# A change to a kernel

A Trainium2 kernel in raw Bass for eight cores. Each change is traced through the code before it is run; then its result is given, and at the end why.

## The inputs

From the reference program:

~~~python
kernel_name = 'mk_recurrent_d1_jaxref_4096_6a0637'
def setup_inputs(seed: int = 0):
    np.random.seed(seed)
    _w = jnp.asarray
    def _L0_attn_setup():
        import math
        import jax, jax.numpy as jnp
        import numpy as np
        B, T, E = (2, 2048, 4096)
        H, HKV = (32, 8)
        DH = E // H
        G = H // HKV
        ROPE_THETA = 500000.0
        ROPE_FACTOR = 32.0
        HI_FREQ_FACTOR = 4.0
        LO_FREQ_FACTOR = 1.0
        ORIG_CTX = 8192
        def _rope_cos_sin(t_len):
            inv_freq = 1.0 / ROPE_THETA ** (jnp.arange(0, DH, 2, dtype=jnp.float32) / DH)
            wavelen = 2.0 * math.pi / inv_freq
            cut_lo = ORIG_CTX / HI_FREQ_FACTOR
            cut_hi = ORIG_CTX / LO_FREQ_FACTOR
            inv_freq = jnp.where(wavelen > cut_hi, inv_freq / ROPE_FACTOR, inv_freq)
            smooth = (ORIG_CTX / wavelen - LO_FREQ_FACTOR) / (HI_FREQ_FACTOR - LO_FREQ_FACTOR)
            smoothed = (1.0 - smooth) * inv_freq / ROPE_FACTOR + smooth * inv_freq
            is_medium = ~(wavelen < cut_hi) & ~(wavelen > cut_lo)
            inv_freq = jnp.where(is_medium, smoothed, inv_freq)
            pos = jnp.arange(t_len, dtype=jnp.float32)
            freqs = pos[:, None] * inv_freq[None, :]
            emb = jnp.concatenate([freqs, freqs], axis=-1)
            return (jnp.cos(emb), jnp.sin(emb))
        def _rotate_half(x):
            x1, x2 = jnp.split(x, 2, axis=-1)
            return jnp.concatenate([-x2, x1], axis=-1)
        key = jax.random.key(seed)
        kx, kq, kk, kv, ko = jax.random.split(key, 5)
        w = lambda k, shape: jax.random.normal(k, shape, jnp.float32) * 0.02
        return {'x': jax.random.normal(kx, (B, T, E), jnp.float32), 'Wq': w(kq, (E, E)), 'Wk': w(kk, (HKV * DH, E)), 'Wv': w(kv, (HKV * DH, E)), 'Wo': w(ko, (E, E))}
    _L0_attn_in = _L0_attn_setup()
    def _L0_ffn_setup():
        import jax, jax.numpy as jnp
        import numpy as np
        ALPHA = 32
        R = 16
        SCALING = ALPHA / R
        key = jax.random.key(seed)
        k1, k2, k3, k4 = jax.random.split(key, 4)
        B_, S, D = (4, 2048, 4096)
        H, r, O = (8, R, 4096)
        x = jax.random.normal(k1, (B_, S, D), dtype=jnp.float32)
        A = jax.random.normal(k2, (H, r, D), dtype=jnp.float32) * 0.02
        Bm = jax.random.normal(k3, (H, O, r), dtype=jnp.float32) * 0.02
        Wr = jax.random.normal(k4, (H, D), dtype=jnp.float32) * 0.02
        br = jnp.zeros((H,), dtype=jnp.float32)
        return {'x': x, 'A': A, 'B': Bm, 'Wr': Wr, 'br': br}
    _L0_ffn_in = _L0_ffn_setup()
    _d = {
        "L0_attn_x": _L0_attn_in["x"],
        "L0_attn_Wq": _L0_attn_in["Wq"],
        "L0_attn_Wk": _L0_attn_in["Wk"],
        "L0_attn_Wv": _L0_attn_in["Wv"],
        "L0_attn_Wo": _L0_attn_in["Wo"],
        "L0_ffn_A": _L0_ffn_in["A"],
        "L0_ffn_B": _L0_ffn_in["B"],
        "L0_ffn_Wr": _L0_ffn_in["Wr"],
        "L0_ffn_br": _L0_ffn_in["br"],
    }
    _x0 = _d["L0_attn_x"]
    _d["L0_attn_x"] = jax.random.normal(jax.random.fold_in(jax.random.key(seed), 1), (8, 2048, 4096), dtype=_x0.dtype)
    del _x0
    return _d
~~~

## The kernel

This version passes the check below. Parts that the changes do not touch are left out, as marked.

~~~python
import math
import numpy as np
from contextlib import ExitStack
import concourse.bass as bass
import concourse.mybir as mybir
from concourse.bass_utils import run_bass_kernel_spmd
F32 = mybir.dt.float32
BF16 = mybir.dt.bfloat16
AF = mybir.ActivationFunctionType
ALU = mybir.AluOpType
AX = mybir.AxisListType
ISQ = 1.0 / math.sqrt(128.0)
LN_EPS = 1e-5
MASKED = -1.0e30
T, E, HKV, GQ = 2048, 4096, 8, 4
NH = HKV * GQ
NEC, TBL, TCH = E // 128, T // 128, T // 512
NSTEP = 16 * NH
LAG = 3
XS = 7
RING = 12
NPR = 7
GROUP_SLICES = (
    [[("Q", 4 * h + 1), ("K", h + 1), ("Q", 4 * h + 2), ("V", h + 1), ("Q", 4 * h + 3), ("Q", 4 * h + 4)]
     for h in range(HKV - 1)]
    + [[("Q", 29), ("Q", 30), ("Q", 31)]]
)
FIRST = 3
SLICES = [("K", 0), ("V", 0), ("A", 0)] + [s for g in GROUP_SLICES for s in g]
NSL = len(SLICES)
LAST_ROW = 50
def piece_table():
    out, base = [], FIRST * 128
    for g, slices in enumerate(GROUP_SLICES):
        chunks = 4 * len(slices)
        halves = 2 * (LAST_ROW if g == HKV - 1 else 64)
        w = [0.0]
        for i in range(halves):
            w.append(w[-1] + 1.0)
        ends = []
        for k in range(1, chunks):
            at = min(range(3, halves - 4, 4), key=lambda i: abs(w[i] / w[-1] - k / chunks))
            ends.append(max(at, ends[-1] + 4 if ends else 3))
        limit = halves - 4 - (halves - 4 - 3) % 4
        for k in range(chunks - 2, -1, -1):
            ends[k] = min(ends[k], limit)
            limit = ends[k] - 4
        ends.append(halves)
        lo = 0
        for k, hi in enumerate(ends):
            for i in range(lo, hi):
                a = round(32 * (w[i] - w[lo]) / (w[hi] - w[lo]))
                b = round(32 * (w[i + 1] - w[lo]) / (w[hi] - w[lo]))
                out.append((base + 32 * k + a, base + 32 * k + b))
            lo = hi
        for i in range(halves, 128):
            out.append((base + 32 * chunks, base + 32 * chunks))
        base += 32 * chunks
    return out
PIECES = piece_table()
ENDS = [[] for _ in range(NSTEP + LAG + 4)]
MIDDLE = {}
USED = {}
for _hs, (_a, _b) in enumerate(PIECES):
    for _m in range(_a, _b):
        if _m % 32 == 31:
            ENDS[_hs // 2].append(_m // 32)
            MIDDLE[_m // 32] = _hs % 2 == 0
        if _m % 128 >= 96 and _m % 4 == 3:
            USED[8 * (_m // 128) + (_m % 32) // 4] = _hs // 2
IN_EIGHTHS = 12
BEFORE = 28
LOADS = [[] for _ in range(NSTEP + LAG + 4)]
for _e in range(BEFORE, 8 * NSL):
    LOADS[max(USED.get(_e - RING, 0), 0)].append(_e)
def unit(s, b):
    hg, r = divmod(s, 16)
    return 24 * hg + (r if r < 8 else 8 + 2 * (r - 8)) + b
def units(s):
    return 1 if s % 16 < 8 else 2
def unit_cols(s, b):
    n = (s % 16 + 1) * 128
    return min(n - 1024 * b, 1024)
NU = 24 * NH
def pv_of(step):
    s0 = step - LAG
    if s0 < 0 or s0 >= NSTEP or s0 % 2 == 0:
        return None
    return s0 // 2
def pvs_before(step):
    return max(0, min(step - LAG, NSTEP) // 2)
def open_chunk(step):
    hs = 2 * step + 1
    if hs >= len(PIECES) or PIECES[hs][0] >= 128 * NSL:
        return None
    return PIECES[hs][0] // 32
def pv_bank(k):
    ci = open_chunk(2 * k + 1 + LAG)
    return k % 2 if ci is None else 1 - ci % 2
def chunk_name(ci):
    kind, i = SLICES[ci // 4]
    return kind, 4 * i + ci % 4
EVENTS = []
for _tc in range(4):
    EVENTS += [("K", _tc), ("Q", _tc)]
EVENTS += [chunk_name(_ci) for _ci in range(4, 4 * NSL) if chunk_name(_ci)[0] != "A"]
EVI = {n: i for i, n in enumerate(EVENTS)}
ROPED, TURNED = {}, {}
for _n in EVENTS:
    if _n[0] == "V":
        TURNED[_n] = ("d_vt%d" % (EVI[_n] % 2), 16 * (len(TURNED) // 2 + 1))
    else:
        ROPED[_n] = len(ROPED) + 1
FIRST8 = [0, 1, 2, 4, 5, 6, 3, 7]
BANK8 = [2, 3, 4, 5, 6, 7, 0, 1]
ORDER = FIRST8 + list(range(8, 4 * NEC))
POS = {n: i for i, n in enumerate(ORDER)}
WBANK = [2, 3, 4, 5, 0, 1]
def w_bank(n):
    return BANK8[POS[n]] if n < 8 else WBANK[(n - 8) % 6]
def b_bank(n):
    return BANK8[POS[n]] if n < 8 else 6 + n % 2
def gt_slot(n):
    return POS[n] % 8
RELOADS = [[] for _ in range(NSTEP + 8)]
for _tc in range(4):
    for _i in range(4):
        _s = max(i for i in range(NSTEP) if 4 * NSL - 4 + _tc in ENDS[i]) + 1 + _i if _tc < 3 else NSTEP
        RELOADS[_s].append((_tc, _i))
RELOADS[NSTEP - 4].append((4, 0))
RELOADS[NSTEP].append((5, 0))
class Sems:
    NAMES = (
        "d_con d_x0 d_x1 d_x2 d_x3 d_x4 d_x5 d_x6 d_s0 d_s1 d_s2 d_s3 d_s4 d_s5 d_s6 d_s7 d_s8 d_s9 d_s10 d_s11 "
        "d_q0a d_q0b d_cs0 d_cs1 d_cs2 d_cs3 d_bc0 d_bc1 d_o00 d_o01 d_o02 d_o03 d_o10 d_o11 d_o12 d_o13 "
        "d_o20 d_o21 d_o22 d_o23 d_lows d_vt0 d_vt1 "
        "d_tr0 d_tr1 d_tr2 d_tr3 d_tr4 d_tr5 d_tr6 d_ctx0 d_ctx1 d_low d_xT0 d_xT1 d_xT2 d_xT3 "
        "d_in0 d_in1 d_in2 d_in3 d_in4 d_in5 d_in6 "
        "d_o0 d_o1 d_o2 d_o3 d_o4 d_o5 d_o6 d_o7 "
        "v_con v_bn v_agg v_rec v_nmr s_std s_aff g_aff t_tr s_xev t_wfree "
        "t_R s_lg t_r1 v_rmx s_rex v_rrc v_rsc t_r2 v_sc8 t_ex s_scE v_lows "
        "t_proj t_q0 s_evac v_rot v_rope t_S v_mx v_nb s_exp v_sum v_rcp v_rhi v_rlo g_diag t_pv v_rb v_ctx "
        "t_B s_silu t_W v_gate g_add"
    ).split()
    def __init__(self, ctx, nc):
        self.h = {n: ctx.enter_context(nc.semaphore(n)) for n in self.NAMES}
    def __getitem__(self, name):
        return self.h[name]
def build_nc():
    nc = bass.Bass("TRN2", target_bir_lowering=False)
    dtt = nc.dram_tensor
    x_tok = dtt("x_tok", [T, E], F32, kind="ExternalInput").ap()
    xT = dtt("xT", [E, T], F32, kind="ExternalInput").ap()
    wq = dtt("wq", [NH * 128, E], F32, kind="ExternalInput").ap()
# ... lines 155 to 170 left out
    with ExitStack() as ctx:
        sb, ps = nc.sbuf_tensor, nc.psum_tensor
        S = Sems(ctx, nc)
# ... lines 174 to 178 left out
        rsw = ctx.enter_context(sb("rsw", [128, 512], BF16))
        id_b = ctx.enter_context(sb("id_b", [128, 128], BF16))
        ones = ctx.enter_context(sb("ones", [128, 128], BF16))
        mask = ctx.enter_context(sb("mask", [128, 128], BF16))
        st = ctx.enter_context(sb("st", [128, 128], F32))
        rhi = ctx.enter_context(sb("rhi", [128, 8], BF16))
        cosb, sinb, lows = wreg[:, 6144:8192], wreg[:, 8192:10240], wreg[:, 8192:10240]
        bigv = big.rearrange("p (c t) -> p c t", t=T)
        with ExitStack() as c1:
            q0w = c1.enter_context(sb("q0w", [128, E], BF16))
            wr_b = c1.enter_context(sb("wr_b", [128, NEC * 8], BF16))
            id_f = c1.enter_context(sb("id_f", [128, 128], F32))
            ee_b = c1.enter_context(sb("ee_b", [8, 128], BF16))
            br_s = c1.enter_context(sb("br_s", [8, 1], F32))
            xb = [c1.enter_context(sb("xb%d" % i, [128, 1024], BF16)) for i in range(3)]
            with ExitStack() as c1x:
                xs = [c1x.enter_context(sb("xs%d" % i, [128, 1024], F32)) for i in range(XS)]
            lg = c1.enter_context(sb("lg", [8, 512], F32))
            rex = c1.enter_context(sb("rex", [128, 64], F32))
            sc8 = c1.enter_context(sb("sc8", [8, T], BF16))
            scE = [c1.enter_context(sb("scE%d" % i, [128, 512], F32)) for i in range(2)]
            lowc = c1.enter_context(sb("lowc", [128, T], BF16))
        with ExitStack() as c2:
            v0 = c2.enter_context(sb("v0", [128, T], BF16))
# ... lines 203 to 212 left out
            _v0 = c3.enter_context(sb("v0_again", [128, T], BF16))
            gt = [c3.enter_context(sb("gt%d" % i, [128, 512], F32)) for i in range(8)]
            w2 = c3.enter_context(sb("w2", [128, E], BF16))
            xt = [c3.enter_context(sb("xt%d" % i, [128, 512], F32)) for i in range(4)]
        kk, vv = [k0, k1], [v0, v1]
        ww = [wreg[:, 0:4096], wreg[:, 4096:8192], w2[:, 0:4096]]
        with ExitStack() as p1:
            tp = [p1.enter_context(ps("tp%d" % i, [128, 1024], BF16)) for i in range(3)]
            kacc = p1.enter_context(ps("kacc", [128, 512], F32))
            qacc = p1.enter_context(ps("qacc", [128, 512], F32))
            racc = p1.enter_context(ps("racc", [128, 512], F32))
            aux0 = p1.enter_context(ps("aux0", [128, 512], F32))
            aux1 = p1.enter_context(ps("aux1", [128, 512], F32))
        with ExitStack() as p2:
            pb = [p2.enter_context(ps("pb%d" % i, [128, 512], F32)) for i in range(2)]
            psS = p2.enter_context(ps("psS", [128, 6 * 512], F32))
        with ExitStack() as p3:
            pw = [p3.enter_context(ps("pw%d" % i, [128, 512], F32)) for i in range(8)]
        SB0 = (0, 53)
        C_EPS, C_RMX, C_RSM, C_RRC = 106, 108, 112, 116
        NM, NB, SM, RS, RC, RL = 0, 12, 24, 40, 48, 56
        def ring_dst(e):
            return wreg[:, (e % RING) * 512:(e % RING) * 512 + 512]
        def ring_w(sl, c):
            o = ((8 * sl + c // 4) % RING) * 512 + (c % 4) * 128
            return wreg[:, o:o + 128]
        def xnt(c, tc):
            return big[:, c * T + tc * 512:c * T + tc * 512 + 512]
        def bc_w(n):
            eb = n // 4
            src = k0 if eb < 16 else v0
            return src[:, eb % 16 * 128:eb % 16 * 128 + 128]
        def load_eighth(e, n):
            if n >= RING:
                sl, j = divmod(n - RING, 8)
                if j == 7:
                    e.wait_ge(S["t_proj"], 4 * sl + 4)
                else:
                    e.wait_ge(S["t_wfree"], 7 * sl + j + 1)
            kind, i = SLICES[n // 8]
            e.dma_start(out=ring_dst(n), in_=wsrc[kind][128 * i:128 * i + 128, 512 * (n % 8):512 * (n % 8) + 512]
                        ).then_inc(S["d_s%d" % (n % RING)], 16)
        def load_tables(e, tc):
            c = slice(512 * tc, 512 * tc + 512)
            e.dma_start(out=cosb[:, c], in_=cos_t[:, c]).then_inc(S["d_cs%d" % tc], 16)
            e.dma_start(out=sinb[:, c], in_=sin_t[:, c]).then_inc(S["d_cs%d" % tc], 16)
        def load_wo(e, eb, part):
            e.dma_start(out=ww[eb % 3][:, 1024 * part:1024 * part + 1024],
                        in_=wo[128 * eb:128 * eb + 128, 1024 * part:1024 * part + 1024]
                        ).then_inc(S["d_o%d%d" % (eb % 3, part)], 16)
        def head_q(s):
            hg, r = divmod(s, 16)
            o = ((4 * hg + r // 4) % 6) * 512 + (r % 4) * 128
            return qr[:, o:o + 128]
        def normalised(e, g):
            tb, q = divmod(g, 4)
            if q in (0, 3):
                e.wait_ge(S["s_aff"], 2 * tb + (1 if q == 0 else 2))
            else:
                e.wait_ge(S["g_aff"], 2 * tb + q)
        def attention_over(e):
            e.wait_ge(S["t_pv"], NSTEP // 2)
            e.wait_ge(S["v_ctx"], NSTEP // 2)
            e.wait_ge(S["d_ctx0"], 16 * NSTEP // 4)
            e.wait_ge(S["d_ctx1"], 16 * NSTEP // 4)
        def run_sync(e):
# ... lines 279 to 296 left out
            for s in range(NSTEP):
# ... lines 298 to 310 left out
                if s == 448 + LAST_ROW + 1:
                    e.wait_ge(S["v_rope"], len(ROPED))
                    e.wait_ge(S["d_low"], 16)
                    e.dma_start(out=lows, in_=lowd[:, :]).then_inc(S["d_lows"], 16)
# ... lines 315 to 321 left out
        def turn_v(e, name):
            h, tc = divmod(name[1], 4)
            e.wait_ge(S["s_evac"], EVI[name] + 1)
            if h >= 2 and tc == 0:
                e.wait_ge(S["t_pv"], 32 * (h - 1))
            e.dma_start_transpose(
                out=vv[h % 2].rearrange("p (j d) -> p j d", d=128)[:, 4 * tc:4 * tc + 4, :],
                in_=raw[EVI[name] % 2][:, :]).then_inc(S[TURNED[name][0]], 16)
        def run_vector(e):
            e.memset(ones[:], 1.0)
            e.memset(st[:, C_EPS:C_EPS + 1], LN_EPS).then_inc(S["v_con"], 1)
            e.wait_ge(S["d_con"], 80)
            e.tensor_copy(id_b[:], id_f[:]).then_inc(S["v_con"], 1)
            e.tensor_copy(wr_b[:], xs[5][:, 0:NEC * 8]).then_inc(S["v_con"], 1)
            e.tensor_copy(mask[:], xs[5][:, 512:640]).then_inc(S["v_con"], 1)
            e.tensor_copy(ee_b[:], xs[5][0:8, 256:384]).then_inc(S["v_con"], 1)
            def stats(tb, q):
                g, b0 = 4 * tb + q, SB0[tb % 2]
                e.wait_ge(S["d_x%d" % (g % XS)], 16 * (g // XS + 1))
                for i in range(2):
                    o = b0 + 12 * q + 6 * i
                    ins = e.bn_stats(st[:, o:o + 6], xs[g % XS][:, 512 * i:512 * i + 512])
                if q == 3:
                    ins.then_inc(S["v_bn"], 1)
            def rope(name):
                kind, n = name
                tc = n % 4
                src = raw[EVI[name] % 2]
                cs, sn = cosb[:, 512 * tc:512 * tc + 512], sinb[:, 512 * tc:512 * tc + 512]
                if kind == "K":
                    h = n // 4
                    dst = kk[h % 2][:, 512 * tc:512 * tc + 512]
                else:
                    dst = qr[:, n % 6 * 512:n % 6 * 512 + 512]
                e.wait_ge(S["s_evac"], EVI[name] + 1)
                if EVI[name] < 8:
                    e.wait_ge(S["d_cs%d" % tc], 32)
                if ROPED[name] > 1:
                    e.wait_ge(S["v_rope"], ROPED[name] - 1)
                e.tensor_tensor(rsw[0:64, :], src[64:128, :], sn[64:128, :], ALU.mult)
                e.tensor_tensor(rsw[64:128, :], src[0:64, :], sn[0:64, :], ALU.mult)
                if kind == "K" and h >= 2:
                    e.wait_ge(S["t_S"], 96 * (h - 1))
                if kind == "Q" and n >= 6:
                    s_old = 16 * ((n - 6) // 4) + 4 * ((n - 6) % 4) + 3
                    e.wait_ge(S["t_S"], unit(s_old, units(s_old) - 1) + 1)
                e.tensor_tensor(dst, src[:], cs, ALU.mult).then_inc(S["v_rot"], 1)
                e.wait_ge(S["v_rot"], ROPED[name])
                e.tensor_tensor(dst, dst, rsw[:], ALU.add).then_inc(S["v_rope"], 1)
            for tb in range(TBL):
                b0 = SB0[tb % 2]
# ... lines 373 to 376 left out
                stats(tb, 2)
                stats(tb, 3)
                e.wait_ge(S["v_bn"], tb + 1)
                e.bn_aggr(st[:, agg:agg + 2], st[:, b0:b0 + 48]).then_inc(S["v_agg"], 1)
                e.wait_ge(S["s_std"], tb + 1)
                e.reciprocal(st[:, rstd:rstd + 1], st[:, std:std + 1]).then_inc(S["v_rec"], 1)
                e.wait_ge(S["v_rec"], tb + 1)
                e.scalar_tensor_tensor(st[:, nmr:nmr + 1], st[:, agg:agg + 1], -1.0, st[:, rstd:rstd + 1],
                                       ALU.mult, ALU.mult).then_inc(S["v_nmr"], 1)
                if i == 3 and tc >= 0:
                    rope(("K", tc))
                if i == 1 and tc >= 1:
                    rope(("Q", tc - 1))
            rope(("Q", 2))
            rope(("K", 3))
            rope(("Q", 3))
            e.wait_ge(S["s_aff"], 2 * TBL)
            e.wait_ge(S["g_aff"], 2 * TBL)
            for tc in range(4):
                e.wait_ge(S["t_r1"], tc + 1)
                e.reduce_max(st[:, C_RMX:C_RMX + 4], aux0[:, 0:32].rearrange("p (a b) -> p a b", b=8),
                             axis=AX.X, negate=True).then_inc(S["v_rmx"], 1)
                e.wait_ge(S["s_rex"], tc + 1)
                e.reciprocal(st[:, C_RRC:C_RRC + 4], st[:, C_RSM:C_RSM + 4]).then_inc(S["v_rrc"], 1)
                e.wait_ge(S["v_rrc"], tc + 1)
                for i in range(4):
                    ins = e.tensor_scalar(rex[:, 32 + 8 * i:40 + 8 * i], rex[:, 8 * i:8 * i + 8],
                                          st[:, C_RRC + i:C_RRC + i + 1], 8.0, ALU.mult, ALU.mult)
                ins.then_inc(S["v_rsc"], 1)
                e.wait_ge(S["t_r2"], tc + 1)
                e.tensor_copy(sc8[:, tc * 512:tc * 512 + 512], aux1[0:8, :]).then_inc(S["v_sc8"], 1)
            for tc in range(4):
                e.wait_ge(S["s_scE"], tc + 1)
                e.wait_ge(S["t_proj"], 8 + tc + 1)
                e.tensor_tensor(lowc[:, tc * 512:tc * 512 + 512], pb[(8 + tc) % 2][:], scE[tc % 2][:],
                                ALU.mult).then_inc(S["v_lows"], 1)
            def row_maximum(s, b):
                u, n = unit(s, b), unit_cols(s, b)
                o = u % 3 * 1024
                e.wait_ge(S["t_S"], u + 1)
                e.reduce_max(st[:, NM + u % 12:NM + u % 12 + 1], psS[:, o:o + n], axis=AX.X,
                             negate=True).then_inc(S["v_mx"], 1)
            for s in range(NSTEP + LAG + 2):
                if s < NSTEP:
                    row_maximum(s, 0)
                if pv_of(s - 1) is not None:
                    k = pv_of(s - 1)
                    e.wait_ge(S["t_pv"], k + 1)
                    if k >= 2:
                        e.wait_ge(S["d_ctx%d" % (k % 2)], 16 * (k // 2))
                    o = pb[pv_bank(k)]
                    if k:
                        e.wait_ge(S["v_ctx"], k)
                    e.tensor_copy(rbs[:], o[:, 256:512]).then_inc(S["v_rb"], 1)
                    e.wait_ge(S["v_rb"], k + 1)
                    e.tensor_tensor(cst[k % 2][:], o[:, 0:256], rbs[:], ALU.mult).then_inc(S["v_ctx"], 1)
                if 1 <= s <= NSTEP:
                    for ci in ENDS[s - 1]:
                        if chunk_name(ci)[0] != "V":
                            rope(chunk_name(ci))
                if s < NSTEP and units(s) == 2:
                    u = unit(s, 1)
                    row_maximum(s, 1)
                    e.wait_ge(S["v_mx"], u + 1)
                    e.tensor_tensor(st[:, NB + s % 12:NB + s % 12 + 1],
                                    st[:, NM + (u - 1) % 12:NM + (u - 1) % 12 + 1],
                                    st[:, NM + u % 12:NM + u % 12 + 1], ALU.min).then_inc(S["v_nb"], 1)
                if s >= 1 and (s - 1) % 2 == 1 and s - 1 < NSTEP:
                    k = (s - 1) // 2
                    u0, u1 = unit(s - 2, 0), unit(s - 1, units(s - 1) - 1)
                    rc = st[:, RC + 2 * (k % 4):RC + 2 * (k % 4) + 2]
                    e.wait_ge(S["s_exp"], u1 + 1)
                    if k >= 4:
                        e.wait_ge(S["g_diag"], k - 3)
                    sm = st[:, SM + u0 % 16:SM + u1 % 16 + 1]
                    if units(s - 1) == 2:
                        rs = st[:, RS + 2 * (k % 4):RS + 2 * (k % 4) + 2]
                        e.reduce_sum(rs, sm.rearrange("p (a b) -> p a b", b=2), axis=AX.X).then_inc(S["v_sum"], 1)
                        e.wait_ge(S["v_sum"], 4 * (k // 8) + k % 8 - 3)
                        e.reciprocal(rc, rs).then_inc(S["v_rcp"], 1)
                    else:
                        e.reciprocal(rc, sm).then_inc(S["v_rcp"], 1)
                    hi = rhi[:, 2 * (k % 4):2 * (k % 4) + 2]
                    e.wait_ge(S["v_rcp"], k + 1)
                    e.tensor_copy(hi, rc).then_inc(S["v_rhi"], 1)
                    e.wait_ge(S["v_rhi"], k + 1)
                    e.tensor_tensor(st[:, RL + 2 * (k % 4):RL + 2 * (k % 4) + 2], rc, hi, ALU.subtract
                                    ).then_inc(S["v_rlo"], 1)
            for p, n in enumerate(ORDER):
                e.wait_ge(S["t_W"], p + 1)
# ... lines 467 to 469 left out
        def run_scalar(e):
            def xevac(g):
                tb, q = divmod(g, 4)
                e.wait_ge(S["t_tr"], g + 1)
                e.copy(bigv[:, 8 * q:8 * q + 8, tb * 128:tb * 128 + 128],
                       tp[g % 3].rearrange("p (c t) -> p c t", t=128)).then_inc(S["s_xev"], 1)
            def norm(g):
                b0 = SB0[g // 4 % 2]
                if g >= 3:
                    e.wait_ge(S["t_tr"], g - 2)
                e.activation(xb[g % 3][:], xs[g % XS][:], AF.Identity, bias=st[:, b0 + 52:b0 + 53],
                             scale=st[:, b0 + 51:b0 + 52]).then_inc(S["s_aff"], 1)
            def evac(name, bank):
                i = EVI[name]
                if i >= 2:
                    old = EVENTS[i - 2]
                    if old[0] == "V":
                        e.wait_ge(S[TURNED[old][0]], TURNED[old][1])
                    else:
                        e.wait_ge(S["v_rope"], ROPED[old])
                e.activation(raw[i % 2][:], bank[:], AF.Copy, bias=0.0,
                             scale=ISQ if name[0] == "K" else 1.0).then_inc(S["s_evac"], 1)
            def evac_k0(tc):
                e.wait_ge(S["t_proj"], tc + 1)
                evac(("K", tc), kacc)
            def evac_q0(tc):
                e.wait_ge(S["t_q0"], tc + 1)
                evac(("Q", tc), qacc)
            def evac_ring(ci):
                e.wait_ge(S["t_proj"], ci + 1)
                evac(chunk_name(ci), pb[ci % 2])
            e.wait_ge(S["v_con"], 1)
            for tb in range(TBL):
                b0 = SB0[tb % 2]
                i, tc = tb % 4, tb // 4 - 1
                e.wait_ge(S["v_agg"], tb + 1)
                e.activation(st[:, b0 + 50:b0 + 51], st[:, b0 + 49:b0 + 50], AF.Sqrt,
                             bias=st[:, C_EPS:C_EPS + 1], scale=1.0).then_inc(S["s_std"], 1)
                e.wait_ge(S["v_nmr"], tb + 1)
                norm(4 * tb)
                if tb:
                    xevac(4 * tb - 1)
                norm(4 * tb + 3)
                xevac(4 * tb)
                xevac(4 * tb + 1)
                xevac(4 * tb + 2)
                if i == 2 and tc >= 0:
                    evac_k0(tc)
                if i == 0 and tc >= 1:
                    evac_q0(tc - 1)
            xevac(4 * TBL - 1)
            evac_q0(2)
            evac_k0(3)
            evac_q0(3)
            e.wait_ge(S["d_con"], 80)
            for tc in range(4):
                e.wait_ge(S["t_R"], tc + 1)
                e.activation(lg[:], racc[0:8, :], AF.Identity, bias=br_s[:, 0:1], scale=1.0).then_inc(S["s_lg"], 1)
                evac_ring(4 + tc)
                e.wait_ge(S["v_rmx"], tc + 1)
                for i in range(4):
                    ins = e.activation(rex[:, 8 * i:8 * i + 8], aux0[:, 8 * i:8 * i + 8], AF.Exp,
                                       bias=st[:, C_RMX + i:C_RMX + i + 1], scale=1.0,
                                       accum_out=st[:, C_RSM + i:C_RSM + i + 1])
                ins.then_inc(S["s_rex"], 1)
            for tc in range(4):
                e.wait_ge(S["t_ex"], tc + 1)
                if tc >= 2:
                    e.wait_ge(S["v_lows"], tc - 1)
                e.activation(scE[tc % 2][:], aux0[:], AF.Copy, bias=0.0, scale=1.0).then_inc(S["s_scE"], 1)
            e.wait_ge(S["d_low"], 16)
            for s in range(NSTEP + 2):
                if s < NSTEP:
                    hg, r = divmod(s, 16)
                    for ci in ENDS[s]:
                        if MIDDLE[ci]:
                            evac_ring(ci)
                    for b in range(units(s)):
                        u, n = unit(s, b), unit_cols(s, b)
                        if units(s) == 1:
                            e.wait_ge(S["v_mx"], u + 1)
                            bias = st[:, NM + u % 12:NM + u % 12 + 1]
                        else:
                            e.wait_ge(S["v_nb"], 8 * hg + r - 7)
                            bias = st[:, NB + s % 12:NB + s % 12 + 1]
                        if u >= NPR:
                            e.wait_ge(S["d_tr%d" % (u % NPR)], 16 * (u // NPR))
                        e.activation(pr[u % NPR][:, 0:n], psS[:, u % 3 * 1024:u % 3 * 1024 + n], AF.Exp,
                                     bias=bias, scale=1.0, accum_out=st[:, SM + u % 16:SM + u % 16 + 1]
                                     ).then_inc(S["s_exp"], 1)
                    for ci in ENDS[s]:
                        if not MIDDLE[ci]:
# ... lines 562 to 571 left out
            for p in range(8):
                n = ORDER[p]
                e.wait_ge(S["t_B"], p + 1)
                if p < 2:
                    e.wait_ge(S["t_S"], NU)
                else:
                    u = max(u for u in range(NU - NPR, NU) if u % NPR == p - 2)
# ... lines 579 to 597 left out
            for j in range(8):
                e.wait_ge(S["d_o%d" % j], 16 * NEC // 2)
        def store_context(e, k):
            hg, kh = divmod(k, 8)
            e.wait_ge(S["v_ctx"], k + 1)
            e.dma_start(out=ctxs[hg * 128:hg * 128 + 128, kh * 256:kh * 256 + 256],
                        in_=cst[k % 2][:]).then_inc(S["d_ctx%d" % (k % 2)], 16)
        def silu(e, n):
            e.activation(gt[gt_slot(n)][:], pw[b_bank(n)][:], AF.Silu, bias=0.0, scale=2.0).then_inc(S["s_silu"], 1)
        def reload(e, tc, i):
            e.wait_ge(S["t_proj"], 4 * NSL - 3 + tc)
            e.wait_ge(S["d_ctx0"], 16 * 4 * 28)
            e.wait_ge(S["d_ctx1"], 16 * 4 * 28)
            e.dma_start(out=bigv[:, 7 * i:7 * i + 7, tc * 512:tc * 512 + 512],
                        in_=ctxs[896 * i:896 * i + 896, tc * 512:tc * 512 + 512].rearrange("(c p) t -> p c t", p=128)
                        ).then_inc(S["d_in%d" % tc], 16)
        def reload_heads(e, lo, hi, t0, t1, i):
            e.wait_ge(S["t_proj"], 4 * NSL)
            e.wait_ge(S["d_ctx0"], 64 * hi)
            e.wait_ge(S["d_ctx1"], 64 * hi)
            e.dma_start(out=bigv[:, lo:hi, t0:t1],
                        in_=ctxs[128 * lo:128 * hi, t0:t1].rearrange("(c p) t -> p c t", p=128)
                        ).then_inc(S["d_in%d" % i], 16)
        def run_gpsimd(e):
            for tb in range(TBL):
                b0 = SB0[tb % 2]
                if tb < 2:
                    for i in range(4):
                        load_eighth(e, 4 * tb + i)
                if tb == 2 or tb == 3:
                    c = slice(2048 * (tb - 2), 2048 * (tb - 2) + 2048)
                    e.dma_start(out=q0w[:, c], in_=wq[0:128, c]).then_inc(S["d_q0a" if tb == 2 else "d_q0b"], 16)
                if 4 <= tb < 8:
                    load_tables(e, tb - 4)
                if 8 <= tb < 12:
                    load_eighth(e, tb)
                e.wait_ge(S["v_nmr"], tb + 1)
                for q in (1, 2):
                    g = 4 * tb + q
                    if g >= 3:
                        e.wait_ge(S["t_tr"], g - 2)
# ... lines 639 to 642 left out
            for s in range(NSTEP + LAG + 2):
                if s >= 2 and (s - 2) % 2 == 1 and s - 2 < NSTEP:
                    k = (s - 2) // 2
                    e.wait_ge(S["v_rlo"], k + 1)
                    if k >= 2:
                        e.wait_ge(S["t_pv"], k - 1)
                    for t in range(2):
                        c = 2 * (k % 4) + t
                        e.tensor_scalar(dhi[k % 2][:, 128 * t:128 * t + 128], id_b[:], st[:, RC + c:RC + c + 1], 0.0,
                                        ALU.mult, ALU.add)
                        ins = e.tensor_scalar(dlo[k % 2][:, 128 * t:128 * t + 128], id_b[:],
                                              st[:, RL + c:RL + c + 1], 0.0, ALU.mult, ALU.add)
                    ins.then_inc(S["g_diag"], 1)
                for n in LOADS[s]:
                    load_eighth(e, n)
                if s == 448 + 40:
                    e.wait_ge(S["t_S"], 96 * (HKV - 1))
                    e.wait_ge(S["t_pv"], 32 * (HKV - 1))
                    e.dma_start(out=k0[:, :], in_=bcat[:, 0:2048]).then_inc(S["d_bc0"], 16)
                    e.dma_start(out=v0[:, :], in_=bcat[:, 2048:4096]).then_inc(S["d_bc1"], 16)
                i = s - (448 + LAST_ROW + 1)
                if 0 <= i < 8:
                    if i == 0:
                        e.wait_ge(S["t_proj"], 4 * NSL)
                        e.wait_ge(S["v_rope"], len(ROPED))
                    load_wo(e, i % 2, i // 2)
            for p, n in enumerate(ORDER):
# ... lines 670 to 680 left out
        def run_tensor(e):
            def product(bank, sl, tc, c):
                if tc == 0 and c % 4 == 0:
                    n = 8 * sl + c // 4
                    e.wait_ge(S["d_s%d" % (n % RING)], 16 * (n // RING + 1))
                ins = e.matmul(bank[:], ring_w(sl, c), xnt(c, tc), start=(c == 0), stop=(c == NEC - 1))
                if c == NEC - 1:
                    ins.then_inc(S["t_proj"], 1)
                elif tc == 3 and c % 4 == 3:
                    ins.then_inc(S["t_wfree"], 1)
            def first_k(tc, c):
                if c == 0 and tc:
                    e.wait_ge(S["s_evac"], EVI[("K", tc - 1)] + 1)
                product(kacc, 0, tc, c)
            def first_q(tc, c):
                if c == 0 and tc:
                    e.wait_ge(S["s_evac"], EVI[("Q", tc - 1)] + 1)
                if tc == 0 and c % 16 == 0:
                    e.wait_ge(S["d_q0a" if c == 0 else "d_q0b"], 16)
                ins = e.matmul(qacc[:], q0w[:, c * 128:c * 128 + 128], xnt(c, tc),
                               start=(c == 0), stop=(c == NEC - 1))
                if c == NEC - 1:
                    ins.then_inc(S["t_q0"], 1)
            def ring_chunk(ci, lo, hi):
                if lo == 0:
                    if ci >= 6:
                        before = chunk_name(ci - 2)
                        if before[0] == "A":
                            e.wait_ge(S["v_lows"], before[1] + 1)
                        else:
                            e.wait_ge(S["s_evac"], EVI[before] + 1)
                for c in range(lo, hi):
                    product(pb[ci % 2], ci // 4, ci % 4, c)
            e.wait_ge(S["v_con"], 2)
            for tb in range(TBL):
                tc = tb // 4 - 1
                for q in range(4):
                    g = 4 * tb + q
                    normalised(e, g)
                    if g >= 3:
                        e.wait_ge(S["s_xev"], g - 2)
                    for i in range(8):
                        ins = e.transpose(tp[g % 3][:, i * 128:i * 128 + 128], xb[g % 3][:, i * 128:i * 128 + 128],
                                          id_b[:])
                    ins.then_inc(S["t_tr"], 1)
                    if tc >= 0:
                        m = 4 * (4 * (tb % 4) + q)
                        if m == 0:
                            e.wait_ge(S["s_xev"], 16 * (tc + 1))
                        for i in range(m, m + 4):
                            if i < 32:
                                first_k(tc, i)
                            else:
                                first_q(tc, i - 32)
            e.wait_ge(S["s_xev"], 4 * TBL)
            for c in range(NEC):
                first_k(3, c)
            for c in range(NEC):
                first_q(3, c)
            e.wait_ge(S["v_con"], 5)
            def router_back(tc):
                e.wait_ge(S["v_rsc"], tc + 1)
                for i in range(4):
                    ins = e.transpose(aux1[0:8, i * 128:i * 128 + 128], rex[:, 32 + 8 * i:40 + 8 * i], id_f[:])
                ins.then_inc(S["t_r2"], 1)
            for tc in range(4):
                if tc:
                    e.wait_ge(S["s_lg"], tc)
                for c in range(NEC):
                    ins = e.matmul(racc[0:8, :], wr_b[:, c * 8:c * 8 + 8], xnt(c, tc),
                                   start=(c == 0), stop=(c == NEC - 1))
                ins.then_inc(S["t_R"], 1)
                if tc:
                    if tc >= 2:
# ... lines 755 to 758 left out
                for i in range(4):
                    ins = e.transpose(aux0[:, 8 * i:8 * i + 8], lg[0:8, i * 128:i * 128 + 128], id_f[0:8, 0:8])
                ins.then_inc(S["t_r1"], 1)
            for tc in range(4):
                if tc == 0:
                    ring_chunk(8, 0, 16)
                    e.wait_ge(S["v_sc8"], 3)
                    router_back(3)
                    ring_chunk(8, 16, 24)
                    e.wait_ge(S["v_sc8"], 4)
                else:
                    ring_chunk(8 + tc, 0, 16)
                    e.wait_ge(S["s_scE"], tc)
                e.matmul(aux0[:], ee_b[:], sc8[:, tc * 512:tc * 512 + 512], start=True, stop=True
                         ).then_inc(S["t_ex"], 1)
                ring_chunk(8 + tc, 24 if tc == 0 else 16, 32)
            def scores(s, b):
                hg, r = divmod(s, 16)
                u, n = unit(s, b), unit_cols(s, b)
                if u >= 3:
                    e.wait_ge(S["s_exp"], u - 2)
                if b == 0:
                    e.wait_ge(S["v_rope"], max(ROPED[("Q", 4 * hg + r // 4)], ROPED[("K", 4 * (hg // 4) + r // 4)]))
                for i in range(0, n, 512):
                    w = min(512, n - i)
                    o = u % 3 * 1024 + i
                    diagonal = b == units(s) - 1 and i + w == n
                    ins = e.matmul(psS[:, o:o + w], head_q(s), kk[hg // 4 % 2][:, 1024 * b + i:1024 * b + i + w],
                                   start=True, stop=not diagonal)
                    if diagonal:
                        ins = e.matmul(psS[:, o + w - 128:o + w], id_b[:], mask[:], start=False, stop=True)
                ins.then_inc(S["t_S"], 1)
            def contexts(k):
                hg, kh = divmod(k, 8)
                s0 = 2 * k + 1
                ci = open_chunk(s0 + LAG)
                if k:
                    e.wait_ge(S["v_ctx"], k)
                last = 4 * NSL - 1 if ci is None else ci - 1
                name = chunk_name(last)
                if name[0] == "A":
                    e.wait_ge(S["v_lows"], name[1] + 1)
                else:
                    e.wait_ge(S["s_evac"], EVI[name] + 1)
                turned, count = TURNED[("V", 4 * (hg // 4) + (2 * kh + 1) // 4)]
                e.wait_ge(S[turned], count)
                for u in range(unit(s0 - 1, 0), unit(s0, units(s0) - 1) + 1):
                    e.wait_ge(S["d_tr%d" % (u % NPR)], 16 * (u // NPR + 1))
                o = pb[pv_bank(k)]
                e.wait_ge(S["g_diag"], k + 1)
                e.matmul(o[:, 256:512], ones[:], dhi[k % 2][:], start=True, stop=False)
                e.matmul(o[:, 256:512], ones[:], dlo[k % 2][:], start=False, stop=True)
                v, p = vv[hg // 4 % 2], pt[k % 2]
                for j in range(2 * kh + 2):
                    lo = 128 if j == 2 * kh + 1 else 0
                    ins = e.matmul(o[:, lo:256], v[:, j * 128:j * 128 + 128], p[:, j * 256 + lo:j * 256 + 256],
                                   start=(j == 0), stop=(j == 2 * kh + 1))
                ins.then_inc(S["t_pv"], 1)
            def pieces(hs):
                if hs >= len(PIECES):
                    return
                a, b = PIECES[hs]
                if a < b:
                    if a % 32 == 0 and pvs_before(hs // 2 + hs % 2):
                        e.wait_ge(S["v_ctx"], pvs_before(hs // 2 + hs % 2))
                    ring_chunk(a // 32, a % 32, a % 32 + b - a)
            def b_product(n):
                if n == ORDER[0]:
                    e.wait_ge(S["d_bc0"], 16)
                    e.wait_ge(S["d_bc1"], 16)
                    e.wait_ge(S["d_lows"], 16)
                tc = n % 4
                e.matmul(pw[b_bank(n)][:], bc_w(n), lows[:, tc * 512:tc * 512 + 512], start=True, stop=True
                         ).then_inc(S["t_B"], 1)
# ... lines 833 to 917 left out
def _slabs(w, n, m):
    f = np.asarray(w, np.float32).reshape(n, m, NEC, 128)
    return np.ascontiguousarray(f.transpose(0, 3, 2, 1).reshape(n * 128, NEC * m))
# ... lines 921 to 924 left out
        wq=_slabs(Wq, NH, 128), wk=_slabs(Wk, HKV, 128), wv=_slabs(Wv, HKV, 128), wo=_slabs(Wo, NEC, 128),
# ... lines 926 to 941 left out
def kernel(L0_attn_x, L0_attn_Wq, L0_attn_Wk, L0_attn_Wv, L0_attn_Wo,
           L0_ffn_A, L0_ffn_B, L0_ffn_Wr, L0_ffn_br):
    x = np.asarray(L0_attn_x, np.float32)
    in_maps = make_inputs(x, L0_attn_Wq, L0_attn_Wk, L0_attn_Wv, L0_attn_Wo,
                          L0_ffn_A, L0_ffn_B, L0_ffn_Wr, L0_ffn_br)
    nc = build_nc()
    res = run_bass_kernel_spmd(nc, in_maps, core_ids=list(range(len(in_maps))))
    out = np.stack([np.asarray(r["outT"], np.float32).T for r in res.results])
    return np.ascontiguousarray(out)
~~~

## The check

Each version is built for the chip and then run in the instruction-level simulator with its race detector on. The run must end, and the outputs must be finite and agree with the reference within bounds. A version can fail by a data race, a semaphore race, a deadlock, NaN or inf, wrong values, a read of memory that it has not written, or a refusal by the build. The simulator fills memory that was never written with NaN and refuses most reads of bytes that still belong to an earlier tile.

## Change 1, to the kernel above

~~~diff
--- before.py
+++ after.py
@@ -17,7 +17,7 @@
 NEC, TBL, TCH = E // 128, T // 128, T // 512
 NSTEP = 16 * NH
 LAG = 3
-XS = 7
+XS = 9
 RING = 12
 NPR = 7
 GROUP_SLICES = (
@@ -25,8 +25,8 @@
      for h in range(HKV - 1)]
     + [[("Q", 29), ("Q", 30), ("Q", 31)]]
 )
-FIRST = 3
-SLICES = [("K", 0), ("V", 0), ("A", 0)] + [s for g in GROUP_SLICES for s in g]
+FIRST = 4
+SLICES = [("K", 0), ("V", 0), ("A", 0), ("Q", 0)] + [s for g in GROUP_SLICES for s in g]
 NSL = len(SLICES)
 LAST_ROW = 50
 def piece_table():
@@ -69,7 +69,7 @@
         if _m % 128 >= 96 and _m % 4 == 3:
             USED[8 * (_m // 128) + (_m % 32) // 4] = _hs // 2
 IN_EIGHTHS = 12
-BEFORE = 28
+BEFORE = 36
 LOADS = [[] for _ in range(NSTEP + LAG + 4)]
 for _e in range(BEFORE, 8 * NSL):
     LOADS[max(USED.get(_e - RING, 0), 0)].append(_e)
@@ -102,7 +102,7 @@
     return kind, 4 * i + ci % 4
 EVENTS = []
 for _tc in range(4):
-    EVENTS += [("K", _tc), ("Q", _tc)]
+    EVENTS += [("K", _tc)]
 EVENTS += [chunk_name(_ci) for _ci in range(4, 4 * NSL) if chunk_name(_ci)[0] != "A"]
 EVI = {n: i for i, n in enumerate(EVENTS)}
 ROPED, TURNED = {}, {}
@@ -131,15 +131,15 @@
 RELOADS[NSTEP].append((5, 0))
 class Sems:
     NAMES = (
-        "d_con d_x0 d_x1 d_x2 d_x3 d_x4 d_x5 d_x6 d_s0 d_s1 d_s2 d_s3 d_s4 d_s5 d_s6 d_s7 d_s8 d_s9 d_s10 d_s11 "
-        "d_q0a d_q0b d_cs0 d_cs1 d_cs2 d_cs3 d_bc0 d_bc1 d_o00 d_o01 d_o02 d_o03 d_o10 d_o11 d_o12 d_o13 "
+        "d_con d_x0 d_x1 d_x2 d_x3 d_x4 d_x5 d_x6 d_x7 d_x8 d_s0 d_s1 d_s2 d_s3 d_s4 d_s5 d_s6 d_s7 d_s8 d_s9 d_s10 d_s11 "
+        "d_cs0 d_cs1 d_cs2 d_cs3 d_bc0 d_bc1 d_o00 d_o01 d_o02 d_o03 d_o10 d_o11 d_o12 d_o13 "
         "d_o20 d_o21 d_o22 d_o23 d_lows d_vt0 d_vt1 "
         "d_tr0 d_tr1 d_tr2 d_tr3 d_tr4 d_tr5 d_tr6 d_ctx0 d_ctx1 d_low d_xT0 d_xT1 d_xT2 d_xT3 "
         "d_in0 d_in1 d_in2 d_in3 d_in4 d_in5 d_in6 "
         "d_o0 d_o1 d_o2 d_o3 d_o4 d_o5 d_o6 d_o7 "
         "v_con v_bn v_agg v_rec v_nmr s_std s_aff g_aff t_tr s_xev t_wfree "
         "t_R s_lg t_r1 v_rmx s_rex v_rrc v_rsc t_r2 v_sc8 t_ex s_scE v_lows "
-        "t_proj t_q0 s_evac v_rot v_rope t_S v_mx v_nb s_exp v_sum v_rcp v_rhi v_rlo g_diag t_pv v_rb v_ctx "
+        "t_proj s_evac v_rot v_rope t_S v_mx v_nb s_exp v_sum v_rcp v_rhi v_rlo g_diag t_pv v_rb v_ctx "
         "t_B s_silu t_W v_gate g_add"
     ).split()
     def __init__(self, ctx, nc):
@@ -185,7 +185,6 @@
         cosb, sinb, lows = wreg[:, 6144:8192], wreg[:, 8192:10240], wreg[:, 8192:10240]
         bigv = big.rearrange("p (c t) -> p c t", t=T)
         with ExitStack() as c1:
-            q0w = c1.enter_context(sb("q0w", [128, E], BF16))
             wr_b = c1.enter_context(sb("wr_b", [128, NEC * 8], BF16))
             id_f = c1.enter_context(sb("id_f", [128, 128], F32))
             ee_b = c1.enter_context(sb("ee_b", [8, 128], BF16))
@@ -219,7 +218,7 @@
         with ExitStack() as p1:
             tp = [p1.enter_context(ps("tp%d" % i, [128, 1024], BF16)) for i in range(3)]
             kacc = p1.enter_context(ps("kacc", [128, 512], F32))
-            qacc = p1.enter_context(ps("qacc", [128, 512], F32))
+            _free = p1.enter_context(ps("free", [128, 512], F32))
             racc = p1.enter_context(ps("racc", [128, 512], F32))
             aux0 = p1.enter_context(ps("aux0", [128, 512], F32))
             aux1 = p1.enter_context(ps("aux1", [128, 512], F32))
@@ -354,7 +353,7 @@
                 else:
                     dst = qr[:, n % 6 * 512:n % 6 * 512 + 512]
                 e.wait_ge(S["s_evac"], EVI[name] + 1)
-                if EVI[name] < 8:
+                if EVI[name] < 4:
                     e.wait_ge(S["d_cs%d" % tc], 32)
                 if ROPED[name] > 1:
                     e.wait_ge(S["v_rope"], ROPED[name] - 1)
@@ -383,13 +382,10 @@
                 e.wait_ge(S["v_rec"], tb + 1)
                 e.scalar_tensor_tensor(st[:, nmr:nmr + 1], st[:, agg:agg + 1], -1.0, st[:, rstd:rstd + 1],
                                        ALU.mult, ALU.mult).then_inc(S["v_nmr"], 1)
-                if i == 3 and tc >= 0:
-                    rope(("K", tc))
                 if i == 1 and tc >= 1:
-                    rope(("Q", tc - 1))
-            rope(("Q", 2))
+                    rope(("K", tc - 1))
+            rope(("K", 2))
             rope(("K", 3))
-            rope(("Q", 3))
             e.wait_ge(S["s_aff"], 2 * TBL)
             e.wait_ge(S["g_aff"], 2 * TBL)
             for tc in range(4):
@@ -410,6 +406,8 @@
                 e.wait_ge(S["t_proj"], 8 + tc + 1)
                 e.tensor_tensor(lowc[:, tc * 512:tc * 512 + 512], pb[(8 + tc) % 2][:], scE[tc % 2][:],
                                 ALU.mult).then_inc(S["v_lows"], 1)
+            for tc in range(4):
+                rope(("Q", tc))
             def row_maximum(s, b):
                 u, n = unit(s, b), unit_cols(s, b)
                 o = u % 3 * 1024
@@ -492,9 +490,6 @@
             def evac_k0(tc):
                 e.wait_ge(S["t_proj"], tc + 1)
                 evac(("K", tc), kacc)
-            def evac_q0(tc):
-                e.wait_ge(S["t_q0"], tc + 1)
-                evac(("Q", tc), qacc)
             def evac_ring(ci):
                 e.wait_ge(S["t_proj"], ci + 1)
                 evac(chunk_name(ci), pb[ci % 2])
@@ -509,18 +504,15 @@
                 norm(4 * tb)
                 if tb:
                     xevac(4 * tb - 1)
+                if i == 0 and tc >= 1:
+                    evac_k0(tc - 1)
                 norm(4 * tb + 3)
                 xevac(4 * tb)
                 xevac(4 * tb + 1)
                 xevac(4 * tb + 2)
-                if i == 2 and tc >= 0:
-                    evac_k0(tc)
-                if i == 0 and tc >= 1:
-                    evac_q0(tc - 1)
             xevac(4 * TBL - 1)
-            evac_q0(2)
+            evac_k0(2)
             evac_k0(3)
-            evac_q0(3)
             e.wait_ge(S["d_con"], 80)
             for tc in range(4):
                 e.wait_ge(S["t_R"], tc + 1)
@@ -537,6 +529,8 @@
                 if tc >= 2:
                     e.wait_ge(S["v_lows"], tc - 1)
                 e.activation(scE[tc % 2][:], aux0[:], AF.Copy, bias=0.0, scale=1.0).then_inc(S["s_scE"], 1)
+            for ci in range(12, 16):
+                evac_ring(ci)
             e.wait_ge(S["d_low"], 16)
             for s in range(NSTEP + 2):
                 if s < NSTEP:
@@ -624,9 +618,6 @@
                 if tb < 2:
                     for i in range(4):
                         load_eighth(e, 4 * tb + i)
-                if tb == 2 or tb == 3:
-                    c = slice(2048 * (tb - 2), 2048 * (tb - 2) + 2048)
-                    e.dma_start(out=q0w[:, c], in_=wq[0:128, c]).then_inc(S["d_q0a" if tb == 2 else "d_q0b"], 16)
                 if 4 <= tb < 8:
                     load_tables(e, tb - 4)
                 if 8 <= tb < 12:
@@ -692,15 +683,6 @@
                 if c == 0 and tc:
                     e.wait_ge(S["s_evac"], EVI[("K", tc - 1)] + 1)
                 product(kacc, 0, tc, c)
-            def first_q(tc, c):
-                if c == 0 and tc:
-                    e.wait_ge(S["s_evac"], EVI[("Q", tc - 1)] + 1)
-                if tc == 0 and c % 16 == 0:
-                    e.wait_ge(S["d_q0a" if c == 0 else "d_q0b"], 16)
-                ins = e.matmul(qacc[:], q0w[:, c * 128:c * 128 + 128], xnt(c, tc),
-                               start=(c == 0), stop=(c == NEC - 1))
-                if c == NEC - 1:
-                    ins.then_inc(S["t_q0"], 1)
             def ring_chunk(ci, lo, hi):
                 if lo == 0:
                     if ci >= 6:
@@ -724,19 +706,14 @@
                                           id_b[:])
                     ins.then_inc(S["t_tr"], 1)
                     if tc >= 0:
-                        m = 4 * (4 * (tb % 4) + q)
+                        m = 2 * (4 * (tb % 4) + q)
                         if m == 0:
                             e.wait_ge(S["s_xev"], 16 * (tc + 1))
-                        for i in range(m, m + 4):
-                            if i < 32:
-                                first_k(tc, i)
-                            else:
-                                first_q(tc, i - 32)
+                        for i in range(m, m + 2):
+                            first_k(tc, i)
             e.wait_ge(S["s_xev"], 4 * TBL)
             for c in range(NEC):
                 first_k(3, c)
-            for c in range(NEC):
-                first_q(3, c)
             e.wait_ge(S["v_con"], 5)
             def router_back(tc):
                 e.wait_ge(S["v_rsc"], tc + 1)
@@ -772,6 +749,8 @@
                 e.matmul(aux0[:], ee_b[:], sc8[:, tc * 512:tc * 512 + 512], start=True, stop=True
                          ).then_inc(S["t_ex"], 1)
                 ring_chunk(8 + tc, 24 if tc == 0 else 16, 32)
+            for ci in range(12, 16):
+                ring_chunk(ci, 0, 32)
             def scores(s, b):
                 hg, r = divmod(s, 16)
                 u, n = unit(s, b), unit_cols(s, b)
~~~

### Trace

1. The diff, hunk by hunk.
 - `XS` 7→9: two more `xs` tiles, [128,1024] F32, 4096 B per partition each.
 - `FIRST` 3→4 and `("Q",0)` added as slice 3: chunks 12..15 become Q0; the `PIECES` base is 512.
 - `BEFORE` 28→36.
 - `EVENTS` opens with K0..K3 only.
 - Semaphores: `d_x7`, `d_x8` added; `d_q0a`, `d_q0b`, `t_q0` removed.
 - `q0w` (E bf16, 8192 B) removed as the first tile of `c1`.
 - `qacc` becomes `_free`, same bank.
 - `rope` table wait for `EVI < 4`; K ropes moved to `tb` 9 and 13 and after the loop; Q0 ropes after the `lowc` products.
 - Scalar: `evac_q0` gone, `evac_k0` moved, `evac_ring(12..15)` before `d_low`.
 - GpSimd: `q0w` loads gone.
 - Tensor: `first_q` gone, `first_k` two per transpose group, `ring_chunk(12..15)` after the router.

2. Space. `c1` loses 8192 B and `xs` gains 2·4096 = 8192 B, so the peak while `xs` is live is unchanged. The overlay tiles after `c1x` (`lg` 2048, `rex` 256, `sc8` 4096, `scE` 4096, `lowc` 4096 = 14592 B) fit within the 36864 B of `xs`. Space closes.

3. Event numbering. K0..K3 are 0..3, V0..V3 (chunks 4..7) are 4..7, A is skipped, Q0 chunks 12..15 are 8..11. ROPED: K 1..4, Q0 5..8. Vector order is K0, K1, K2, K3, then Q0 0..3, matching. Scalar order is K0..K3, V in the router loop, then 12..15, matching. `s_evac` counts agree.

4. Can the moved `evac_k0` deadlock? At `tb`=8 PE does the transposes for g=32 (needing `norm(32)`), then waits `s_xev` 32, then `s_evac` ≥ 1 in `first_k(1,0)`. Scalar at `tb`=8 issues `norm(32)`, `xevac(31)`, then `evac_k0(0)`, which needs `t_proj` 1. PE reached that at `tb`=7 q=3 (m=30, c=30 and 31). No cycle. At `tb`=12 the same holds with K1. At the end `evac_k0(2)` then `evac_k0(3)`: the former precedes PE's `first_k(3,0)` wait `s_evac` ≥ 3. K2 needs `v_rope` 1, given by `rope(("K",0))` at vector `tb`=9. K3 needs `v_rope` 2, given at `tb`=13. Closed.

5. Ring accounting. `product` increments `t_wfree` seven times per slice and `t_proj` four times, slice 3 included. `load_eighth(24)` waits on sl=1, j=4; eighth 35 on sl=2, j=7, `t_proj` 12. Eighths from 36 come from `LOADS`. Who loads 12..35 is partly left out, in `run_gpsimd`. The printed formulas agree with the new slice.

6. `ring_chunk(12)` uses `pb[0]`, whose previous tenant is chunk 10 (A2): it waits `v_lows` ≥ 3. Chunk 13 waits `v_lows` 4, chunk 14 waits for evacuation of 12. Scalar's `evac_ring(12)` is after all `scE` copies, and vector's `lowc` products do not wait on it. No cycle. Q0 evacuations wait V2 and V3 turns for `raw`, and Q0(2) waits `v_rope` 5, given by vector after the lows. Closed.

7. Tables: Q0 ropes no longer wait `d_cs`. Vector waited `d_cs0..3` ≥ 32 in ropes K0..K3 earlier on its own queue, so the tables have landed. Closed.

8. Now the addresses behind the removed tile. The code has `with ExitStack() as c1:` closed, then at the same indentation `with ExitStack() as c2:` whose first tile is `v0` ([128,2048] bf16, 4096 B). `c3` begins with `v0_again` to hold those same bytes, which shows that a reopened stack starts from the same base. So `v0` sits at `c1`'s base. Before the change bytes 0..4095 of that base lay inside `q0w` (0..8191), dead once `first_q(3, ...)` ended. After it the base holds:
 - `wr_b`: 32·8·2 = 512 B, 0..511
 - `id_f`: 128·4 = 512 B, 512..1023
 - `ee_b`: 256 B, from 1024
 - `br_s`: then 4 B plus any padding
 - `xb[0]` 2048 B and part of `xb[1]`.
 Does anything write `v0` while those constants are still needed?

9. Writer: `turn_v(("V",tc))` for head 0, `out=vv[0]...[:, 4*tc:4*tc+4, :]`, 512 columns = 1024 B. For tc=0 that is bytes 0..1023: exactly `wr_b` and `id_f`. Its printed waits are `s_evac` ≥ 5 and nothing further, since `h >= 2` is false. `s_evac` 5 comes from scalar's `evac_ring(4)` in the router's first trip, right after `s_lg` = 1.

10. Readers: PE in router trip tc=1 waits `s_lg` ≥ 1 and runs 32 matmuls with `wr_b[:, c*8:c*8+8]`; trips 2 and 3 do likewise. `id_f` is read by each `aux0` transpose and by each `router_back`. PE has no printed wait on `d_vt0`, and `turn_v` has no wait on `t_R`, `t_r1` or `t_r2`. So the DMA write and the tc=1 reads have no order.

11. Could the left-out lines of `run_sync` delay the turn until the router is over? `evac(("V",2))` has i=6, old = `EVENTS[4]` = V0, a V, so scalar waits `d_vt0` ≥ 16 inside router trip tc=2, ahead of `s_rex` 3. `v_rsc` 3 and so `router_back(2)` lie behind `s_rex` 3. The turn of V0 must therefore land before `router_back(2)` reads `id_f`; a turn held until the router ended would hang instead. `id_f` then holds V data when those transposes come to read it, on every schedule. The unseen call site cannot rescue this.

12. The turn for tc=1 covers bytes 1024..2047, that is `ee_b`, `br_s` and part of `xb[0]`. `br_s` is the bias of each `lg` activation and `ee_b` is the stationary operand of the later `t_ex` matmuls. V3's evacuation waits for this turn (`d_vt1`), and scalar's `s_rex` 4 follows it, so `ee_b` is overwritten before `t_ex`. The `xb` tiles are dead by then.

13. Which fault shows first? Bytes of `wr_b` and `id_f` are written by a DMA on the sync queue while PE may be reading them, with only `s_evac` behind the DMA and only `s_lg` behind PE's tc=1 reads of `wr_b`. The Trainium skill's architecture page says that engines are independent and meet only through semaphores, and that unsynchronised access to the same memory is a hazard. With the race detector on, this pair is met in the router before any output is compared. Wrong router scores are the consequence if the race goes unreported; the read of bytes since handed to `v0` is the alternative label.

14. Weighing: the event order, ring, banks and queue orders hold up. The certain fault is the removal of `q0w` as the cushion under `v0`: V0's transposes land on live router constants, unordered against their reads. The forecast is failure, expected first as a data race, with wrong values or a foreign-tile read behind it.

Verdict before the run: it fails with a data race (chance of passing: 5 in 100).

### Result

The version failed with a data race.

~~~text
RaceCondition: Single-core race (core 0)
WRITE(v0) without proper synchronization with prior op READ(wr_b) which is PE instruction #709, but this WRITE is only synchronized with PE instructions through #704. The current op is SDMA packets on HWDGE queue of SP (qSPDynamicHW) engines 0,1,2,3,4,5,6,7,8,9,10,11,12,13,14,15 (#69 on engine 0).
Prior Instruction I-18378 :  PE Matmult out=[dt.float32@racc_set:[[512, 8], [1, 512]]] in=[dt.bfloat16@big_set+512:[[65536, 128], [1, 512]], dt.bfloat16@wr_b_set:[[256, 128], [1, 8]]] start_tensor_calc=True stop_tensor_calc=False tile_size=(128, 32) tile_position=(0, 0) 
Current Instruction I-171 :  SP DmaTransposeAnt out=[dt.bfloat16@v0_set:[[2048, 128], [128, 4], [1, 128]]] in=[dt.bfloat16@raw0_set:[[512, 128], [1, 512]]] tile_src_rows=16 tile_src_cols=128  update:S[d_vt0]+=16
~~~

## Trying a fix

Steps 8 to 10 found this: SP's transpose into `v0` (I-171, `d_vt0`) is ordered only through PE #704, while #709 (I-18378) reads `wr_b`. Step 12 adds `ee_b` and `br_s`. Dead bytes must lead `c1`; `xb`, 6144 B, covers `v0`'s 4096 B.

~~~diff
--- before.py
+++ after.py
@@ -186,9 +186,9 @@
         bigv = big.rearrange("p (c t) -> p c t", t=T)
         with ExitStack() as c1:
+            xb = [c1.enter_context(sb("xb%d" % i, [128, 1024], BF16)) for i in range(3)]
             wr_b = c1.enter_context(sb("wr_b", [128, NEC * 8], BF16))
             id_f = c1.enter_context(sb("id_f", [128, 128], F32))
             ee_b = c1.enter_context(sb("ee_b", [8, 128], BF16))
             br_s = c1.enter_context(sb("br_s", [8, 1], F32))
-            xb = [c1.enter_context(sb("xb%d" % i, [128, 1024], BF16)) for i in range(3)]
             with ExitStack() as c1x:
                 xs = [c1x.enter_context(sb("xs%d" % i, [128, 1024], F32)) for i in range(XS)]
~~~

The first turn waits `s_evac` 5, which follows `t_proj` 5 and so every transpose that reads `xb`. The constants start at byte 6144, beyond `v0`, and the space total is unchanged. The remaining risk is a left-out `c2` tile over bytes 6144 and up that is written before `t_ex` 4; the attention tiles likely wait longer, since Scalar waits `d_low` first. Later steps of the new order are so far unrun, but their counts agree. Chance of passing: 82 in 100.

The patched version passed the check.

The run confirms the patch, which was not run on a chip. It cures the fault: `v0` now covers dead `xb` bytes, with no wait added and no overlap or part of the change given up. "Dead bytes must lead `c1`" is too strong, since `v0` could also be placed off the constants. Where the other `c2` tiles lie and when they are written was guessed from left-out lines; the pass reports no clash there.

## Why change 1 failed

The rule is the architecture page's in the Trainium skill: engines meet only through semaphores. Before the change `q0w` protected these lines, because its last `first_q` matmul preceded the V chunks in PE order. A chip would be harmed: `evac(("V",2))` waits for the V0 turn before `s_rex` 3, so `id_f` is overwritten before `router_back(2)` (not run).

The trace in hindsight. Steps 8 and 9 decided it: base reuse, then the V0 turn onto `wr_b` and `id_f`. The message names that write, and its reader is the tc=1 matmul of step 10.

Step 10 is false in "PE has no printed wait on `d_vt0`": `contexts` has `e.wait_ge(S[turned], count)`, which for head 0, first block, is `d_vt0` ≥ 16. It stands after the router, so the race remains.

Steps 11 and 12 name further overwrites, of `id_f` and `ee_b`. The patched version has neither, since both tiles now lie beyond the 4096 B of `v0`. The result settles the base reuse, which step 8 inferred from `v0_again`. Step 5 left the loading of eighths 12..35 to unseen lines, and its "partly" is too weak, since no printed call loads any of them; the patched version's run shows no fault there.

To carry over. When a change removes, resizes or moves a tile in a scope whose base a later scope reuses, work out which tiles now lie under each tile of the later scope, and check that every later write is ordered, directly or through a chain of waits, after the last accesses to the bytes it covers.
